# A change to a kernel

A Trainium2 kernel in raw Bass. Each change is traced through the code before it is run; then its result is given, and at the end why.

## The inputs

From the reference program:

~~~python
kernel_name = 'mk_adaln_d1_jaxref_r8_32c2e7'
~~~

The reference program's inputs, by name, type and shape:

~~~text
L0_attn_hidden_states: float32 [2, 1024, 256]
L0_attn_c_attn_w: float32 [256, 768]
L0_attn_c_attn_b: float32 [768]
L0_attn_c_proj_w: float32 [256, 256]
L0_attn_c_proj_b: float32 [256]
L0_attn_cam_gate: float32 [128]
L0_attn_cam_w0: float32 [1]
L0_attn_cam_w1: float32 [1]
L0_ffn_proj1: float32 [1024, 256]
L0_ffn_proj1_bias: float32 [1024]
L0_ffn_proj2: float32 [256, 1024]
L0_ffn_proj2_bias: float32 [256]
L0_ffn_gate_w: float32 [256, 8]
L0_c: float32 [2, 256]
L0_wmod: float32 [256, 1536]
~~~

## The kernel

This version passes the check below. Parts that the changes do not touch are left out, as marked.

~~~python
import concourse.bass as bass
from concourse import mybir
from contextlib import ExitStack
F32 = mybir.dt.float32
F32R = mybir.dt.float32r
ACT = mybir.ActivationFunctionType
ALU = mybir.AluOpType
AX = mybir.AxisListType
P = 128
B, S, E, H = 2, 1024, 256, 1024
DK = 128
EC, HC = E // P, H // P
T = S // P
HALF = 512
TH = HALF // P
QSCALE = 0.25
EPS = 1e-5
DEPTH = 0.5
NV = DK + E
UNITS = 2 * T
C_CT, C_BQ, C_BK, C_BVC, C_BV, C_GATE, C_B1, C_W0, C_W1 = 0, 4, 6, 8, 9, 11, 12, 20, 21
NCOLS = 22
def adaln_block_kernel(nc, x, cols, wmod, w_attn, wv_t, wp, rows, w1_t, w2_t, out):
    x_v = x.rearrange("b (t p) e -> p (b t) e", p=P)
# ... lines 25 to 27 left out
    with ctx:
        def sb(name, shape, dt=F32, scope=ctx):
            return scope.enter_context(nc.sbuf_tensor(name, shape, dt))
        def sem(name):
            return ctx.enter_context(nc.semaphore(name))
        x_all = sb("x_all", [P, B * T, E])
        ident = sb("ident", [P, P])
        cols_sb = sb("cols_sb", [P, NCOLS])
        exps = sb("exps", [P, EC * B + 1])
        sct = sb("sct", [P, EC, B])
        lw_arg = sb("lw_arg", [P, 1])
        lw_scaled = sb("lw_scaled", [P, 1])
        lw_scr = sb("lw_scr", [P, 1])
        bq_scaled = sb("bq_scaled", [P, EC])
        gate_bias = sb("gate_bias", [P, 1])
        minus_half = sb("minus_half", [P, TH])
        modc = sb("modc", [P, B, 8])
        gates = sb("gates", [P, B, 2, E])
        consts = sb("consts", [P, B, 2, E])
        wqk_hi, wqk_lo = (sb(f"wqk_{n}", [P, EC, 2 * E], F32R) for n in ("hi", "lo"))
        wv_hi, wv_lo = (sb(f"wv_{n}", [P, EC, NV], F32R) for n in ("hi", "lo"))
        w1_hi, w1_lo = (sb(f"w1_{n}", [P, EC, H], F32R) for n in ("hi", "lo"))
        w2_hi, w2_lo = (sb(f"w2_{n}", [P, HC, E], F32R) for n in ("hi", "lo"))
        bst = sb("bst", [P, T, 6])
        mv = sb("mv", [P, T, 2])
        ve = sb("ve", [P, T])
        rstd = sb("rstd", [P, T])
        xn = sb("xn", [P, TH, E])
        h32 = sb("h32", [P, 2, HALF])
        f32s = sb("f32s", [P, 3, HALF])
        q_hi, q_lo = (sb(f"q_{n}", [P, EC, S], F32R) for n in ("hi", "lo"))
        k_hi, k_lo = (sb(f"k_{n}", [P, EC, S], F32R) for n in ("hi", "lo"))
        v_hi, v_lo = (sb(f"v_{n}", [P, T, NV], F32R) for n in ("hi", "lo"))
# ... lines 61 to 70 left out
        ht_hi, ht_lo = (sb(f"ht_{n}", [P, EC, S], F32R) for n in ("hi", "lo"))
        with raw:
            wattn_raw = sb("wattn_raw", [P, EC, 3 * E], scope=raw)
            wvt_raw = sb("wvt_raw", [P, EC, E], scope=raw)
            wp_raw = sb("wp_raw", [P, EC, E], scope=raw)
            scb = sb("scb", [P, EC, B, P // B], scope=raw)
            bvb = sb("bvb", [P, EC, P], scope=raw)
# ... lines 78 to 81 left out
        pt_hi, pt_lo = (sb(f"pt_{n}", [P, 2, T, 2 * P], F32R) for n in ("hi", "lo"))
        gt_hi, gt_lo = (a[:, :, :, :].rearrange("p a t n -> p (a t n)")
                        .rearrange("p (h n) -> p h n", n=HALF) for a in (pt_hi, pt_lo))
        s_ps = [ctx.enter_context(nc.psum_tensor(f"s_ps{i}", [P, 2 * HALF], F32)) for i in range(2)]
        t_ps = [ctx.enter_context(nc.psum_tensor(f"t_ps{i}", [P, HALF], F32)) for i in range(2)]
        a_ps = [ctx.enter_context(nc.psum_tensor(f"a_ps{i}", [P, HALF], F32)) for i in range(2)]
        def s_bank(k):
            return s_ps[k // 2][:, (k % 2) * HALF:(k % 2 + 1) * HALF]
        def f(ap):
            return ap.bitcast(F32)
        cols_in, wmod1_in, wmod2_in, wqk_in, wv_in, wvt_in, wp_in, rows_in, w1_in, w2_in = (
            sem(n) for n in ("cols_in", "wmod1_in", "wmod2_in", "wqk_in", "wv_in", "wvt_in", "wp_in", "rows_in",
                             "w1_in", "w2_in"))
        x_in = [sem(f"x_in{i}") for i in range(2 * B)]
        const_ready, ident_ready, bias_ready, lw_ready, exps_ready, plus1_ready, recip_ready, sct_ready, silu_ready, \
            mod1_psum, mod2_psum, mod_copied, mod_ready, gate_psum, gate_copied, gates_spread, gate_abs, gate_sign, gate_floor, \
            wvp_psum, row_psum, row_added, const_other, consts_ready, wqk_hi_ready, wqk_lo_ready, \
# ... lines 99 to 109 left out
        bst_ready, mv_ready, ve_ready, rstd_ready = (
            [lsem(f"{name}{norm}_ready", 2) for norm in (1, 2)] for name in ("bst", "mv", "ve", "rstd"))
        xn_ready = lsem("xn_ready", 4)
        ht_psum = lsem("ht_psum", 8)
        h32_ready = lsem("h32_ready", 8)
        hhi_ready = lsem("hhi_ready", 8)
        hlo_ready = lsem("hlo_ready", 8)
        qk_psum = lsem("qk_psum", 8)
        qk32_ready = lsem("qk32_ready", 8)
        qkhi_ready = lsem("qkhi_ready", 8)
        qklo_ready = lsem("qklo_ready", 8)
        v_psum = lsem("v_psum", T)
# ... lines 122 to 149 left out
        def wait(eng, s, it, k):
            assert 1 <= k <= per[s]
            eng.wait_ge(s, it * per[s] + k)
        def mm3(o, st_hi, st_lo, mv_hi, mv_lo, first=True, last=True):
            nc.tensor.matmul(o, st_hi, mv_hi, start=first, stop=False)
            nc.tensor.matmul(o, st_hi, mv_lo, start=False, stop=False)
            return nc.tensor.matmul(o, st_lo, mv_hi, start=False, stop=last)
# ... lines 157 to 162 left out
        A_JOBS = [(0, "wvp", 0)]
# ... lines 164 to 168 left out
        A_READ_OUT = {"v": vlo_ready, "qk": qk32_ready, "ctx": tanh_ready, "pv": o1_ready, "f2": t2_ready,
                      "wvp": wv_lo_ready, "gate": gate_copied, "row": row_added}
        T_JOBS = []
        for b in range(B):
            if b == 0:
                T_JOBS += [(0, "mod", 0)]
            T_JOBS += [(b, "h", r) for r in range(4)]
            if b == 0:
                T_JOBS += [(0, "mod", 1)]
            T_JOBS += [(b, "p", n) for n in range(2 * UNITS)] + [(b, "h", r) for r in range(4, 8)]
        T_READ_OUT = {"h": h32_ready, "p": ptlo_ready, "mod": mod_copied}
        def a_bank(b, kind, k):
            return a_ps[A_JOBS.index((b, kind, k)) % 2]
        def t_bank(b, kind, k):
            return t_ps[T_JOBS.index((b, kind, k)) % 2]
        def read_out(jobs, signals, job):
            n = jobs.index(job)
            if n < 2:
                return None
            b, kind, k = jobs[n - 2]
            s = signals[kind]
            return s, b * per.get(s, 0) + k + 1
        def gelu_of(n):
            return prob[:, (n % 6) // 2, (n % 2) * HALF:(n % 2 + 1) * HALF]
        def own_half(b):
            return slice(b * P // B, (b + 1) * P // B)
        def other_half(b):
            return own_half(B - 1 - b)
        def add_result(eng, e, b, t):
            wait(eng, t2_ready, b, t + 1)
            wait(eng, x2c_ready, b, t + 1)
            xt = x_all[:, b * T + t, :]
            e.tensor_tensor(xt, xt, o1[:, t % 2, :], ALU.add).then_inc(y_ready, 1)
        QK_JOBS = [(0, 0), (2, 0), (2, 1), (0, 1), (1, 0), (3, 0), (1, 1), (3, 1)]
        block = ctx.enter_context(nc.Block())
        @block.sync
        def _(sp):
            def load_x(h):
                sp.dma_start(x_all[:, h * TH:(h + 1) * TH, :], x_v[:, h * TH:(h + 1) * TH, :]).then_inc(x_in[h], 16)
            wa = w_attn.rearrange("(c p) n -> p c n", p=P)
            wm = wmod.rearrange("(c p) n -> p c n", p=P)
            sp.dma_start(cols_sb[:, :], cols).then_inc(cols_in, 16)
            load_x(0)
            sp.dma_start(wmod1_raw[:, :, :], wm[:, :, 0:2 * E]).then_inc(wmod1_in, 16)
            sp.dma_start(wattn_raw[:, :, 0:2 * E], wa[:, :, 0:2 * E]).then_inc(wqk_in, 16)
            load_x(1)
            sp.dma_start(wvt_raw[:, :, :], wv_t.rearrange("(c p) n -> p c n", p=P)).then_inc(wvt_in, 16)
            sp.dma_start(wp_raw[:, :, :], wp.rearrange("(c p) n -> p c n", p=P)).then_inc(wp_in, 16)
            sp.dma_start(wattn_raw[:, :, 2 * E:3 * E], wa[:, :, 2 * E:3 * E]).then_inc(wv_in, 16)
            sp.dma_start(wmod2_raw[:, :, :], wm[:, :, 2 * E:6 * E]).then_inc(wmod2_in, 16)
            sp.dma_start(consts[:, 0, :, :].rearrange("p v n -> p (v n)"), rows.partition_broadcast(P))\
                .then_inc(rows_in, 16)
            load_x(2)
            load_x(3)
            sp.wait_ge(gate_floor, 2)
            for b in range(B):
                src = gate_own[own_half(b), :].rearrange("p (v n) -> p v n", v=2)
                for half in (own_half(b), other_half(b)):
                    sp.dma_start(gates[half, b, :, :], src).then_inc(gates_spread, 16)
            wait(sp, v_psum, 0, T)
            wait(sp, qk_psum, 0, 8)
            sp.dma_start(w1_raw[:, :, :], w1_t.rearrange("(c p) n -> p c n", p=P)).then_inc(w1_in, 16)
            sp.dma_start(w2_raw[:, :, :], w2_t.rearrange("(c p) n -> p c n", p=P)).then_inc(w2_in, 16)
            for b in range(B):
                for t in range(T):
                    wait(sp, y_ready, b, t + 1)
                    sp.dma_start(out_v[:, b * T + t, :], x_all[:, b * T + t, :]).then_inc(y_out, 16)
            sp.wait_ge(y_out, 16 * B * T)
        @block.gpsimd
        def _(pool):
            G = nc.gpsimd
            G.memset(ident[:, :], 0.0).then_inc(const_ready, 1)
            G.memset(minus_half[:, :], -0.5).then_inc(const_ready, 1)
            pool.wait_ge(const_ready, 2)
            G.affine_select(out=ident[:, :], in_=ident[:, :], compare_op=ALU.not_equal, fill=1.0,
                            base=0, pattern=[[-1, P]], channel_multiplier=1).then_inc(ident_ready, 1)
            def inv_std(b, n):
                h = slice((n % 2) * TH, (n % 2 + 1) * TH)
                wait(pool, ve_ready[n // 2], b, n % 2 + 1)
                G.tensor_tensor(rstd[:, h], ve[:, h], minus_half[:, :], ALU.pow).then_inc(rstd_ready[n // 2], 1)
            def divide_by_sum(b, u):
                wait(pool, rinv_ready, b, u + 1)
                G.tensor_scalar(prob[:, u % 3, :], prob[:, u % 3, :], rinv[:, u:u + 1], 1.0,
                                ALU.mult, ALU.mult).then_inc(pnorm_ready, 1)
            def split_ffn(n):
                src, hi, lo, arrived = (w1_raw, w1_hi, w1_lo, w1_in) if n < 4 else (w2_raw, w2_hi, w2_lo, w2_in)
# ... lines 255 to 274 left out
            def floor_gates():
# ... lines 276 to 280 left out
                G.tensor_scalar(gate_own, gate_own, 4.0, 0.5, ALU.mult, ALU.max).then_inc(gate_floor, 1)
                pool.wait_ge(gate_floor, 1)
                G.tensor_tensor(gate_own, gate_own, gate_sgn, ALU.mult).then_inc(gate_floor, 1)
            def finish_consts():
                pool.wait_ge(row_added, 1)
                pool.wait_ge(gates_spread, 16 * 2 * B)
                G.tensor_tensor(consts[:, 1, :, :], consts[:, 0, :, :], gates[:, 1, :, :], ALU.mult).then_inc(const_other, 1)
                pool.wait_ge(const_other, 1)
                G.tensor_tensor(consts[:, 0, :, :], consts[:, 0, :, :], gates[:, 0, :, :], ALU.mult).then_inc(consts_ready, 1)
            inv_std(0, 0)
            pool.wait_ge(wqk_hi_ready, 1)
            G.tensor_tensor(wqk_lo[:, :, :], wattn_raw[:, :, 0:2 * E], f(wqk_hi[:, :, :]), ALU.subtract)\
                .then_inc(wqk_lo_ready, 1)
            inv_std(0, 1)
            for b in range(B):
                for s in range(UNITS):
                    if s < T:
# ... lines 298 to 330 left out
        def _(act):
            A = nc.scalar.activation
            act.wait_ge(cols_in, 16)
            A(exps[:, 0:EC * B], cols_sb[:, C_CT:C_CT + EC * B], ACT.Exp, scale=-1.0).then_inc(exps_ready, 1)
            act.wait_ge(lw_ready, 1)
            A(exps[:, EC * B:EC * B + 1], lw_arg[:, :], ACT.Exp, scale=-1.0).then_inc(exps_ready, 1)
            act.wait_ge(wqk_in, 16)
            A(wqk_hi[:, :, :], wattn_raw[:, :, 0:2 * E], ACT.Copy).then_inc(wqk_hi_ready, 1)
            def affine(b, r):
                wait(act, ht_psum, b, r + 1)
                if r >= 2 or b:
                    act.wait_ge(hlo_ready, b * 8 + r - 1)
                act.wait_ge(mod_ready, 1 + r // 4)
                v = 4 * (r // 4) + r % 2
                A(h32[:, r % 2, :], t_bank(b, "h", r)[:, :], ACT.Identity,
                  scale=modc[:, b, v + 2:v + 3], bias=modc[:, b, v:v + 1]).then_inc(h32_ready, 1)
            def qk_bias(b, j):
                m, h = QK_JOBS[j]
                wait(act, qk_psum, b, j + 1)
                if j >= 3:
                    wait(act, qklo_ready, b, j - 2)
                src = s_bank(j) if j < 4 else a_bank(b, "qk", j)[:, :]
                if m < 2:
                    a = A(f32s[:, j % 3, :], src, ACT.Identity, scale=QSCALE, bias=bq_scaled[:, m:m + 1])
                else:
                    a = A(f32s[:, j % 3, :], src, ACT.Identity, bias=cols_sb[:, C_BK + m - 2:C_BK + m - 1])
                a.then_inc(qk32_ready, 1)
            def v_high(b, t):
                wait(act, v_psum, b, t + 1)
                A(v_hi[:, t, :], a_bank(b, "v", t)[:, 0:NV], ACT.Copy).then_inc(vhi_ready, 1)
            def prob_high(b, u):
                for g in range(2):
                    wait(act, t_psum, b, 2 * u + g + 1)
                    if b == 0 and u == 0:
                        act.wait_ge(wv_lo_ready, 1)
                    A(pt_hi[:, (u // 2) % 2, 4 * g:4 * g + 4, (u % 2) * P:(u % 2 + 1) * P],
                      t_bank(b, "p", 2 * u + g)[:, :].rearrange("p (t n) -> p t n", n=P),
                      ACT.Copy).then_inc(pthi_ready, 1)
            def softmax_exp(b, u):
                wait(act, nmax_ready, b, u + 1)
                if b and u < 3:
                    wait(act, glo_ready, b - 1, 2 * HC)
                if u >= 3:
                    wait(act, t_psum, b, 2 * (u - 2))
                A(prob[:, u % 3, :], s_ps[u % 2][:, :], ACT.Exp, bias=nmax[:, u:u + 1],
                  accum_out=rsum[:, u:u + 1]).then_inc(exp_ready, 1)
# ... lines 377 to 385 left out
            def gelu(b, n):
                wait(act, f1_psum, b, n + 1)
                if n >= 6:
                    wait(act, glo_ready, b, n - 5)
                A(gelu_of(n), s_bank(n % 4), ACT.Gelu,
                  bias=cols_sb[:, C_B1 + n % HC:C_B1 + n % HC + 1]).then_inc(gelu_ready, 1)
                wait(act, gelu_ready, b, n + 1)
                A(gt_hi[:, n % HC, :], gelu_of(n), ACT.Copy).then_inc(ghi_ready, 1)
            affine(0, 0)
            affine(0, 1)
            for b in range(B):
                if b == 0:
                    act.wait_ge(wv_in, 16)
                    A(wv_hi[:, :, 0:DK], wattn_raw[:, :, 2 * E:2 * E + DK], ACT.Copy)
                    act.wait_ge(wvp_psum, 1)
                    A(wv_hi[:, :, DK:NV], a_bank(0, "wvp", 0)[:, :].rearrange("p (c n) -> p c n", c=EC), ACT.Copy)\
                        .then_inc(wv_hi_ready, 1)
                    affine(0, 2)
                    affine(0, 3)
                for j in range(0 if b == 0 else 1, 4):
                    qk_bias(b, j)
                    if j >= 1:
                        v_high(b, j - 1)
                for s in range(UNITS + 2):
                    if s >= 2:
# ... lines 411 to 440 left out
        @block.vector
        def _(dve):
            V = nc.vector
            dve.wait_ge(cols_in, 16)
            V.tensor_scalar(lw_arg[:, :], cols_sb[:, C_W1:C_W1 + 1], DEPTH, cols_sb[:, C_W0:C_W0 + 1],
                            ALU.mult, ALU.add).then_inc(lw_ready, 1)
            V.tensor_scalar(bq_scaled[:, :], cols_sb[:, C_BQ:C_BQ + 2], QSCALE, None, ALU.mult)
            V.tensor_tensor(gate_bias[:, :], cols_sb[:, C_BVC:C_BVC + 1], cols_sb[:, C_GATE:C_GATE + 1], ALU.mult)
            V.tensor_copy(bvb[:, :, :], cols_sb[:, C_BV:C_BV + 2].rearrange("p (c a) -> p c a", a=1)
                          .to_broadcast([P, EC, P])).then_inc(bias_ready, 1)
            dve.wait_ge(exps_ready, 2)
            V.tensor_scalar(exps[:, :], exps[:, :], 1.0, None, ALU.add).then_inc(plus1_ready, 1)
            dve.wait_ge(plus1_ready, 1)
            V.reciprocal(exps[:, :], exps[:, :]).then_inc(recip_ready, 1)
            dve.wait_ge(recip_ready, 1)
            V.tensor_tensor(sct[:, :, :], cols_sb[:, C_CT:C_CT + EC * B].rearrange("p (c b) -> p c b", b=B),
                            exps[:, 0:EC * B].rearrange("p (c b) -> p c b", b=B), ALU.mult).then_inc(sct_ready, 1)
            V.tensor_scalar(lw_scaled[:, :], exps[:, EC * B:EC * B + 1], QSCALE, None, ALU.mult)
            dve.wait_ge(sct_ready, 1)
            V.tensor_copy(scb[:, :, :, :].rearrange("p c b n -> p (c b) n"),
                          sct[:, :, :].rearrange("p c b -> p (c b)").rearrange("p (m a) -> p m a", a=1)
                          .to_broadcast([P, EC * B, P // B])).then_inc(silu_ready, 1)
            def norm_stats(b, n):
                h = n % 2
                if n < 2:
                    dve.wait_ge(x_in[2 * b + h], 16)
                for t in range(h * TH, (h + 1) * TH):
                    if n >= 2:
                        wait(dve, x2_ready, b, t + 1)
                    last = V.bn_stats(bst[:, t, :], x_all[:, b * T + t, :])
                last.then_inc(bst_ready[n // 2], 1)
                wait(dve, bst_ready[n // 2], b, n % 2 + 1)
                for t in range(h * TH, (h + 1) * TH):
                    last = V.bn_aggr(mv[:, t, :], bst[:, t, :])
                last.then_inc(mv_ready[n // 2], 1)
                wait(dve, mv_ready[n // 2], b, n % 2 + 1)
                V.tensor_scalar(ve[:, h * TH:(h + 1) * TH], mv[:, h * TH:(h + 1) * TH, 1], EPS, None, ALU.add)\
                    .then_inc(ve_ready[n // 2], 1)
            def norm_apply(b, n):
                h = n % 2
                wait(dve, rstd_ready[n // 2], b, n % 2 + 1)
                if n or b:
                    dve.wait_ge(ht_psum, b * 8 + 2 * n)
                for t in range(TH):
                    j = h * TH + t
                    last = V.tensor_scalar(xn[:, t, :], x_all[:, b * T + j, :], mv[:, j, 0:1], rstd[:, j:j + 1],
                                           ALU.subtract, ALU.mult)
                last.then_inc(xn_ready, 1)
            def h_split(b, r):
                h, c = (r // 2) % 2, r % 2
                wait(dve, h32_ready, b, r + 1)
                if b == 0 and r == 4:
                    dve.wait_ge(wffn_lo, 8)
                dst = (slice(None), c, slice(h * HALF, (h + 1) * HALF))
                V.tensor_copy(ht_hi[dst], h32[:, r % 2, :]).then_inc(hhi_ready, 1)
                wait(dve, hhi_ready, b, r + 1)
                V.tensor_tensor(ht_lo[dst], h32[:, r % 2, :], f(ht_hi[dst]), ALU.subtract).then_inc(hlo_ready, 1)
            def qk_split(b, j):
                m, h = QK_JOBS[j]
                hi, lo = (q_hi, q_lo) if m < 2 else (k_hi, k_lo)
                dst = (slice(None), m % 2, slice(h * HALF, (h + 1) * HALF))
                wait(dve, qk32_ready, b, j + 1)
                V.tensor_copy(hi[dst], f32s[:, j % 3, :]).then_inc(qkhi_ready, 1)
                wait(dve, qkhi_ready, b, j + 1)
                V.tensor_tensor(lo[dst], f32s[:, j % 3, :], f(hi[dst]), ALU.subtract).then_inc(qklo_ready, 1)
            def v_low(b, t):
                wait(dve, vhi_ready, b, t + 1)
                V.tensor_tensor(v_lo[:, t, :], a_bank(b, "v", t)[:, 0:NV], f(v_hi[:, t, :]), ALU.subtract)\
                    .then_inc(vlo_ready, 1)
# ... lines 510 to 554 left out
            def mod_columns(n):
                dve.wait_ge((mod1_psum, mod2_psum)[n], 1)
                V.tensor_copy(modc[:, :, 4 * n:4 * n + 4],
                              t_bank(0, "mod", n)[:, 0:8].rearrange("p (b v) -> p b v", b=B)).then_inc(mod_copied, 1)
                dve.wait_ge(mod_copied, n + 1)
                c = modc[:, :, 4 * n + 2:4 * n + 4]
                V.tensor_scalar(c, c, 1.0, None, ALU.add).then_inc(mod_ready, 1)
            norm_stats(0, 0)
            norm_apply(0, 0)
            mod_columns(0)
            norm_stats(0, 1)
            h_split(0, 0)
            h_split(0, 1)
            norm_apply(0, 1)
            for b in range(B):
                if b == 0:
                    dve.wait_ge(wv_hi_ready, 1)
                    V.tensor_tensor(wv_lo[:, :, 0:DK], wattn_raw[:, :, 2 * E:2 * E + DK], f(wv_hi[:, :, 0:DK]), ALU.subtract)
                    V.tensor_tensor(wv_lo[:, :, DK:NV], a_bank(0, "wvp", 0)[:, :].rearrange("p (c n) -> p c n", c=EC),
                                    f(wv_hi[:, :, DK:NV]), ALU.subtract).then_inc(wv_lo_ready, 1)
                    h_split(0, 2)
                    h_split(0, 3)
                for j in range(0 if b == 0 else 1, 4):
                    qk_split(b, j)
                    if j >= 1:
                        v_low(b, j - 1)
                for s in range(UNITS + 2):
                    if s < UNITS:
# ... lines 583 to 647 left out
        def _(pe):
            M = nc.tensor.matmul
            def a_free(b, kind, k):
                if (w := read_out(A_JOBS, A_READ_OUT, (b, kind, k))) is not None:
                    pe.wait_ge(*w)
            def t_free(b, kind, k):
                if (w := read_out(T_JOBS, T_READ_OUT, (b, kind, k))) is not None:
                    pe.wait_ge(*w)
            def modulation(n):
                pe.wait_ge((wmod1_in, wmod2_in)[n], 16)
                pe.wait_ge(sct_ready, 1)
                t_free(0, "mod", n)
                o = t_bank(0, "mod", n)[:, 0:8].rearrange("p (b v) -> p b v", b=B)
                for v in range(4):
                    w, col = (wmod1_raw, v * P) if n == 0 else (wmod2_raw, E + v * P)
                    for k in range(EC):
                        last = M(o[:, :, v], w[:, k, col:col + P], sct[:, k, :], start=k == 0, stop=k == EC - 1)
                last.then_inc((mod1_psum, mod2_psum)[n], 1)
            def gate_rows():
                pe.wait_ge(wmod2_in, 16)
                pe.wait_ge(silu_ready, 1)
                a_free(0, "gate", 0)
                for v, col in enumerate((0, 3 * E)):
                    for k in range(EC):
                        last = M(a_bank(0, "gate", 0)[:, v * E:(v + 1) * E],
                                 scb[:, k, :, :].rearrange("p b n -> p (b n)"), wmod2_raw[:, k, col:col + E],
                                 start=k == 0, stop=k == EC - 1)
                last.then_inc(gate_psum, 1)
            def fold_projection():
                pe.wait_ge(wvt_in, 16)
                pe.wait_ge(wp_in, 16)
                o = a_bank(0, "wvp", 0)
                for m in range(EC):
                    for k in range(EC):
                        last = M(o[:, m * E:(m + 1) * E], wvt_raw[:, k, m * P:(m + 1) * P], wp_raw[:, k, :],
                                 start=k == 0, stop=k == EC - 1)
                last.then_inc(wvp_psum, 1)
            def bias_row():
                pe.wait_ge(bias_ready, 1)
# ... lines 687 to 690 left out
            def h_transpose(b, r):
                wait(pe, xn_ready, b, r // 2 + 1)
                t_free(b, "h", r)
                c = r % 2
                for t in range(TH):
                    last = nc.tensor.transpose(t_bank(b, "h", r)[:, t * P:(t + 1) * P], xn[:, t, c * P:(c + 1) * P],
                                               ident[:, :])
                last.then_inc(ht_psum, 1)
            def qk_project(b, j):
                m, h = QK_JOBS[j]
                if j < 4:
                    wait(pe, hlo_ready, b, 2 * h + 2)
                    if b:
                        wait(pe, gelu_ready, b - 1, 2 * HC - 3 + j)
                    o = s_bank(j)
                else:
                    a_free(b, "qk", j)
                    o = a_bank(b, "qk", j)[:, :]
                n = slice(h * HALF, (h + 1) * HALF)
                for k in range(EC):
                    last = mm3(o, wqk_hi[:, k, m * P:(m + 1) * P], wqk_lo[:, k, m * P:(m + 1) * P],
                               ht_hi[:, k, n], ht_lo[:, k, n], k == 0, k == EC - 1)
                last.then_inc(qk_psum, 1)
            def v_project(b, t):
                wait(pe, hlo_ready, b, 2 * (t // TH) + 2)
                a_free(b, "v", t)
                n = slice(t * P, (t + 1) * P)
                for k in range(EC):
                    last = mm3(a_bank(b, "v", t)[:, 0:NV], ht_hi[:, k, n], ht_lo[:, k, n], wv_hi[:, k, :],
                               wv_lo[:, k, :], k == 0, k == EC - 1)
                last.then_inc(v_psum, 1)
            def scores(b, u):
                n = slice((u % T) * P, (u % T + 1) * P)
                if u == 0:
                    wait(pe, qklo_ready, b, 3)
                if u == 2:
                    wait(pe, qklo_ready, b, 4)
                if u == 1:
                    wait(pe, qk32_ready, b, 4)
                if u >= 2:
                    wait(pe, exp_ready, b, u - 1)
                if u == T:
                    wait(pe, qklo_ready, b, 8)
                if u >= T and u % 2 == 0:
                    wait(pe, qplo_ready, b, (u - T) // 2 + 1)
# ... lines 736 to 782 left out
            def ffn_down(b, i, c0, c1):
# ... lines 784 to 786 left out
                for c in range(c0, c1):
                    if i % TH == 0:
                        wait(pe, glo_ready, b, (i // TH) * HC + c + 1)
                    last = mm3(a_bank(b, "f2", i)[:, 0:E], gt_hi[:, c, n], gt_lo[:, c, n], w2_hi[:, c, :],
                               w2_lo[:, c, :], c == 0, c == HC - 1)
                if c1 == HC:
                    last.then_inc(f2_psum, 1)
            modulation(0)
            pe.wait_ge(ident_ready, 1)
            h_transpose(0, 0)
            h_transpose(0, 1)
            fold_projection()
            pe.wait_ge(wqk_lo_ready, 1)
            qk_project(0, 0)
            h_transpose(0, 2)
            h_transpose(0, 3)
            for b in range(B):
                for j in range(1, 4):
                    qk_project(b, j)
                    if b == 0 and j == 1:
                        pe.wait_ge(wv_lo_ready, 1)
                    if j >= 1:
                        v_project(b, j - 1)
                for s in range(UNITS + 2):
                    if s < UNITS:
# ... lines 812 to 860 left out
def kernel(L0_attn_hidden_states, L0_attn_c_attn_w, L0_attn_c_attn_b, L0_attn_c_proj_w, L0_attn_c_proj_b,
# ... lines 862 to 873 left out
        np.broadcast_to(np.asarray(L0_attn_cam_w0), (P, 1)), np.broadcast_to(np.asarray(L0_attn_cam_w1), (P, 1))], axis=1)
# ... lines 875 to 888 left out
    args = [nc.dram_tensor(n, a.shape, mybir.dt.from_np(a.dtype), kind="ExternalInput").ap() for n, a in arrays.items()]
    out = nc.dram_tensor("out", (B, S, E), F32, kind="ExternalOutput").ap()
# ... lines 891 to 894 left out
~~~

## The check

Each version is built for the chip and then run in the instruction-level simulator with its race detector on. The run must end, and the outputs must be finite and agree with the reference within bounds. A version can fail by a data race, a semaphore race, a deadlock, NaN or inf, wrong values, a read of memory that it has not written, or a refusal by the build. The simulator fills memory that was never written with NaN and refuses most reads of bytes that still belong to an earlier tile.

## Change 1, to the kernel above

~~~diff
--- before.py
+++ after.py
@@ -92,7 +92,10 @@
         cols_in, wmod1_in, wmod2_in, wqk_in, wv_in, wvt_in, wp_in, rows_in, w1_in, w2_in = (
             sem(n) for n in ("cols_in", "wmod1_in", "wmod2_in", "wqk_in", "wv_in", "wvt_in", "wp_in", "rows_in",
                              "w1_in", "w2_in"))
-        x_in = [sem(f"x_in{i}") for i in range(2 * B)]
+        x_in = [sem(f"x_in{i}") for i in range(TH + 2)]
+        warm_ready, wv_raw_hi, wv_raw_lo = (sem(n) for n in ("warm_ready", "wv_raw_hi", "wv_raw_lo"))
+        bst_first, mv_first, ve_first, rstd_first, xn_first = (
+            sem(n) for n in ("bst_first", "mv_first", "ve_first", "rstd_first", "xn_first"))
         const_ready, ident_ready, bias_ready, lw_ready, exps_ready, plus1_ready, recip_ready, sct_ready, silu_ready, \
             mod1_psum, mod2_psum, mod_copied, mod_ready, gate_psum, gate_copied, gates_spread, gate_abs, gate_sign, gate_floor, \
             wvp_psum, row_psum, row_added, const_other, consts_ready, wqk_hi_ready, wqk_lo_ready, \
@@ -170,8 +173,6 @@
                       "wvp": wv_lo_ready, "gate": gate_copied, "row": row_added}
         T_JOBS = []
         for b in range(B):
-            if b == 0:
-                T_JOBS += [(0, "mod", 0)]
             T_JOBS += [(b, "h", r) for r in range(4)]
             if b == 0:
                 T_JOBS += [(0, "mod", 1)]
@@ -186,7 +187,7 @@
             if n < 2:
                 return None
             b, kind, k = jobs[n - 2]
-            s = signals[kind]
+            s = hlo_ready if (b, kind) == (0, "h") and k < 4 else signals[kind]
             return s, b * per.get(s, 0) + k + 1
         def gelu_of(n):
             return prob[:, (n % 6) // 2, (n % 2) * HALF:(n % 2 + 1) * HALF]
@@ -203,23 +204,25 @@
         block = ctx.enter_context(nc.Block())
         @block.sync
         def _(sp):
-            def load_x(h):
-                sp.dma_start(x_all[:, h * TH:(h + 1) * TH, :], x_v[:, h * TH:(h + 1) * TH, :]).then_inc(x_in[h], 16)
+            def load_x(i, t, n):
+                sp.dma_start(x_all[:, t:t + n, :], x_v[:, t:t + n, :]).then_inc(x_in[i], 16)
             wa = w_attn.rearrange("(c p) n -> p c n", p=P)
             wm = wmod.rearrange("(c p) n -> p c n", p=P)
+            load_x(0, 0, 2)
             sp.dma_start(cols_sb[:, :], cols).then_inc(cols_in, 16)
-            load_x(0)
+            load_x(1, 2, 2)
             sp.dma_start(wmod1_raw[:, :, :], wm[:, :, 0:2 * E]).then_inc(wmod1_in, 16)
             sp.dma_start(wattn_raw[:, :, 0:2 * E], wa[:, :, 0:2 * E]).then_inc(wqk_in, 16)
-            load_x(1)
             sp.dma_start(wvt_raw[:, :, :], wv_t.rearrange("(c p) n -> p c n", p=P)).then_inc(wvt_in, 16)
             sp.dma_start(wp_raw[:, :, :], wp.rearrange("(c p) n -> p c n", p=P)).then_inc(wp_in, 16)
+            load_x(2, 4, 2)
+            load_x(3, 6, 2)
             sp.dma_start(wattn_raw[:, :, 2 * E:3 * E], wa[:, :, 2 * E:3 * E]).then_inc(wv_in, 16)
             sp.dma_start(wmod2_raw[:, :, :], wm[:, :, 2 * E:6 * E]).then_inc(wmod2_in, 16)
             sp.dma_start(consts[:, 0, :, :].rearrange("p v n -> p (v n)"), rows.partition_broadcast(P))\
                 .then_inc(rows_in, 16)
-            load_x(2)
-            load_x(3)
+            load_x(4, T, TH)
+            load_x(5, T + TH, TH)
             sp.wait_ge(gate_floor, 2)
             for b in range(B):
                 src = gate_own[own_half(b), :].rearrange("p (v n) -> p v n", v=2)
@@ -242,6 +245,29 @@
             pool.wait_ge(const_ready, 2)
             G.affine_select(out=ident[:, :], in_=ident[:, :], compare_op=ALU.not_equal, fill=1.0,
                             base=0, pattern=[[-1, P]], channel_multiplier=1).then_inc(ident_ready, 1)
+            pool.wait_ge(cols_in, 16)
+            G.tensor_scalar(lw_arg[:, :], cols_sb[:, C_W1:C_W1 + 1], DEPTH, cols_sb[:, C_W0:C_W0 + 1],
+                            ALU.mult, ALU.add).then_inc(lw_ready, 1)
+            G.tensor_scalar(bq_scaled[:, :], cols_sb[:, C_BQ:C_BQ + 2], QSCALE, 1.0, ALU.mult, ALU.mult)
+            G.tensor_tensor(gate_bias[:, :], cols_sb[:, C_BVC:C_BVC + 1], cols_sb[:, C_GATE:C_GATE + 1], ALU.mult)
+            pool.wait_ge(exps_ready, 2)
+            G.tensor_scalar(exps[:, :], exps[:, :], 1.0, 1.0, ALU.add, ALU.mult).then_inc(plus1_ready, 1)
+            pool.wait_ge(recip_ready, 1)
+            G.tensor_tensor(sct[:, :, :], cols_sb[:, C_CT:C_CT + EC * B].rearrange("p (c b) -> p c b", b=B),
+                            exps[:, 0:EC * B].rearrange("p (c b) -> p c b", b=B), ALU.mult).then_inc(sct_ready, 1)
+            G.tensor_scalar(lw_scaled[:, :], exps[:, EC * B:EC * B + 1], QSCALE, 1.0, ALU.mult, ALU.mult)
+            def inv_std_pair(h, g):
+                n = slice(h * TH + 2 * g, h * TH + 2 * g + 2)
+                pool.wait_ge(ve_ready[0] if g else ve_first, h + 1)
+                G.tensor_tensor(rstd[:, n], ve[:, n], minus_half[:, 0:2], ALU.pow)\
+                    .then_inc(rstd_ready[0] if g else rstd_first, 1)
+            def wqk_low(i):
+                pool.wait_ge(wqk_hi_ready, i + 1)
+                for k in range(EC):
+                    src, hi, lo = (a[:, k, :].rearrange("p (v m n) -> p v m n", m=EC, n=P)[:, :, i, :]
+                                   for a in (wattn_raw[:, :, 0:2 * E], wqk_hi, wqk_lo))
+                    last = G.tensor_tensor(lo, src, f(hi), ALU.subtract)
+                last.then_inc(wqk_lo_ready, 1)
             def inv_std(b, n):
                 h = slice((n % 2) * TH, (n % 2 + 1) * TH)
                 wait(pool, ve_ready[n // 2], b, n % 2 + 1)
@@ -287,11 +313,22 @@
                 G.tensor_tensor(consts[:, 1, :, :], consts[:, 0, :, :], gates[:, 1, :, :], ALU.mult).then_inc(const_other, 1)
                 pool.wait_ge(const_other, 1)
                 G.tensor_tensor(consts[:, 0, :, :], consts[:, 0, :, :], gates[:, 0, :, :], ALU.mult).then_inc(consts_ready, 1)
-            inv_std(0, 0)
-            pool.wait_ge(wqk_hi_ready, 1)
-            G.tensor_tensor(wqk_lo[:, :, :], wattn_raw[:, :, 0:2 * E], f(wqk_hi[:, :, :]), ALU.subtract)\
-                .then_inc(wqk_lo_ready, 1)
-            inv_std(0, 1)
+            inv_std_pair(0, 0)
+            inv_std_pair(0, 1)
+            wqk_low(0)
+            G.tensor_copy(bvb[:, :, :], cols_sb[:, C_BV:C_BV + 2].rearrange("p (c a) -> p c a", a=1)
+                          .to_broadcast([P, EC, P])).then_inc(bias_ready, 1)
+            pool.wait_ge(sct_ready, 1)
+            G.tensor_copy(scb[:, :, :, :].rearrange("p c b n -> p (c b) n"),
+                          sct[:, :, :].rearrange("p c b -> p (c b)").rearrange("p (m a) -> p m a", a=1)
+                          .to_broadcast([P, EC * B, P // B])).then_inc(silu_ready, 1)
+            pool.wait_ge(wv_raw_hi, 1)
+            G.tensor_tensor(wv_lo[:, :, 0:DK], wattn_raw[:, :, 2 * E:2 * E + DK], f(wv_hi[:, :, 0:DK]), ALU.subtract)\
+                .then_inc(wv_raw_lo, 1)
+            inv_std_pair(1, 0)
+            inv_std_pair(1, 1)
+            wait(pool, xn_ready, 0, 2)
+            wqk_low(1)
             for b in range(B):
                 for s in range(UNITS):
                     if s < T:
@@ -334,8 +371,12 @@
             A(exps[:, 0:EC * B], cols_sb[:, C_CT:C_CT + EC * B], ACT.Exp, scale=-1.0).then_inc(exps_ready, 1)
             act.wait_ge(lw_ready, 1)
             A(exps[:, EC * B:EC * B + 1], lw_arg[:, :], ACT.Exp, scale=-1.0).then_inc(exps_ready, 1)
-            act.wait_ge(wqk_in, 16)
-            A(wqk_hi[:, :, :], wattn_raw[:, :, 0:2 * E], ACT.Copy).then_inc(wqk_hi_ready, 1)
+            def wqk_high(i):
+                for k in range(EC):
+                    src, hi = (a[:, k, :].rearrange("p (v m n) -> p v m n", m=EC, n=P)[:, :, i, :]
+                               for a in (wattn_raw[:, :, 0:2 * E], wqk_hi))
+                    last = A(hi, src, ACT.Copy)
+                last.then_inc(wqk_hi_ready, 1)
             def affine(b, r):
                 wait(act, ht_psum, b, r + 1)
                 if r >= 2 or b:
@@ -344,6 +385,13 @@
                 v = 4 * (r // 4) + r % 2
                 A(h32[:, r % 2, :], t_bank(b, "h", r)[:, :], ACT.Identity,
                   scale=modc[:, b, v + 2:v + 3], bias=modc[:, b, v:v + 1]).then_inc(h32_ready, 1)
+            def h_high(r):
+                if r < 2:
+                    wait(act, ht_psum, 0, r + 1)
+                    act.wait_ge(mod_ready, 1)
+                c, n = r % 2, slice(r // 2 * HALF, (r // 2 + 1) * HALF)
+                A(ht_hi[:, c, n], t_bank(0, "h", r)[:, :], ACT.Identity,
+                  scale=modc[:, 0, c + 2:c + 3], bias=modc[:, 0, c:c + 1]).then_inc(hhi_ready, 1)
             def qk_bias(b, j):
                 m, h = QK_JOBS[j]
                 wait(act, qk_psum, b, j + 1)
@@ -355,6 +403,11 @@
                 else:
                     a = A(f32s[:, j % 3, :], src, ACT.Identity, bias=cols_sb[:, C_BK + m - 2:C_BK + m - 1])
                 a.then_inc(qk32_ready, 1)
+            def qk_high(j):
+                m, h = QK_JOBS[j]
+                scale, bias = (QSCALE, bq_scaled[:, m:m + 1]) if m < 2 else (1.0, cols_sb[:, C_BK + m - 2:C_BK + m - 1])
+                A((q_hi if m < 2 else k_hi)[:, m % 2, h * HALF:(h + 1) * HALF], s_bank(j), ACT.Identity,
+                  scale=scale, bias=bias).then_inc(qkhi_ready, 1)
             def v_high(b, t):
                 wait(act, v_psum, b, t + 1)
                 A(v_hi[:, t, :], a_bank(b, "v", t)[:, 0:NV], ACT.Copy).then_inc(vhi_ready, 1)
@@ -363,6 +416,7 @@
                     wait(act, t_psum, b, 2 * u + g + 1)
                     if b == 0 and u == 0:
                         act.wait_ge(wv_lo_ready, 1)
+                        act.wait_ge(wqk_lo_ready, 2)
                     A(pt_hi[:, (u // 2) % 2, 4 * g:4 * g + 4, (u % 2) * P:(u % 2 + 1) * P],
                       t_bank(b, "p", 2 * u + g)[:, :].rearrange("p (t n) -> p t n", n=P),
                       ACT.Copy).then_inc(pthi_ready, 1)
@@ -391,20 +445,35 @@
                   bias=cols_sb[:, C_B1 + n % HC:C_B1 + n % HC + 1]).then_inc(gelu_ready, 1)
                 wait(act, gelu_ready, b, n + 1)
                 A(gt_hi[:, n % HC, :], gelu_of(n), ACT.Copy).then_inc(ghi_ready, 1)
-            affine(0, 0)
-            affine(0, 1)
+            act.wait_ge(wqk_in, 16)
+            wqk_high(0)
+            h_high(0)
+            h_high(1)
+            wqk_high(1)
+            act.wait_ge(wv_in, 16)
+            A(wv_hi[:, :, 0:DK], wattn_raw[:, :, 2 * E:2 * E + DK], ACT.Copy).then_inc(wv_raw_hi, 1)
+            act.wait_ge(wvp_psum, 1)
+            A(wv_hi[:, :, DK:NV], a_bank(0, "wvp", 0)[:, :].rearrange("p (c n) -> p c n", c=EC), ACT.Copy)\
+                .then_inc(wv_hi_ready, 1)
+            qk_bias(0, 0)
+            qk_high(0)
+            qk_bias(0, 1)
+            v_high(0, 0)
+            qk_high(1)
+            affine(0, 2)
+            affine(0, 3)
+            v_high(0, 1)
+            h_high(2)
+            h_high(3)
+            v_high(0, 2)
             for b in range(B):
                 if b == 0:
-                    act.wait_ge(wv_in, 16)
-                    A(wv_hi[:, :, 0:DK], wattn_raw[:, :, 2 * E:2 * E + DK], ACT.Copy)
-                    act.wait_ge(wvp_psum, 1)
-                    A(wv_hi[:, :, DK:NV], a_bank(0, "wvp", 0)[:, :].rearrange("p (c n) -> p c n", c=EC), ACT.Copy)\
-                        .then_inc(wv_hi_ready, 1)
-                    affine(0, 2)
-                    affine(0, 3)
-                for j in range(0 if b == 0 else 1, 4):
-                    qk_bias(b, j)
-                    if j >= 1:
+                    for j in range(2, 4):
+                        qk_bias(b, j)
+                        qk_high(j)
+                else:
+                    for j in range(1, 4):
+                        qk_bias(b, j)
                         v_high(b, j - 1)
                 for s in range(UNITS + 2):
                     if s >= 2:
@@ -441,29 +510,53 @@
         @block.vector
         def _(dve):
             V = nc.vector
-            dve.wait_ge(cols_in, 16)
-            V.tensor_scalar(lw_arg[:, :], cols_sb[:, C_W1:C_W1 + 1], DEPTH, cols_sb[:, C_W0:C_W0 + 1],
-                            ALU.mult, ALU.add).then_inc(lw_ready, 1)
-            V.tensor_scalar(bq_scaled[:, :], cols_sb[:, C_BQ:C_BQ + 2], QSCALE, None, ALU.mult)
-            V.tensor_tensor(gate_bias[:, :], cols_sb[:, C_BVC:C_BVC + 1], cols_sb[:, C_GATE:C_GATE + 1], ALU.mult)
-            V.tensor_copy(bvb[:, :, :], cols_sb[:, C_BV:C_BV + 2].rearrange("p (c a) -> p c a", a=1)
-                          .to_broadcast([P, EC, P])).then_inc(bias_ready, 1)
-            dve.wait_ge(exps_ready, 2)
-            V.tensor_scalar(exps[:, :], exps[:, :], 1.0, None, ALU.add).then_inc(plus1_ready, 1)
-            dve.wait_ge(plus1_ready, 1)
-            V.reciprocal(exps[:, :], exps[:, :]).then_inc(recip_ready, 1)
-            dve.wait_ge(recip_ready, 1)
-            V.tensor_tensor(sct[:, :, :], cols_sb[:, C_CT:C_CT + EC * B].rearrange("p (c b) -> p c b", b=B),
-                            exps[:, 0:EC * B].rearrange("p (c b) -> p c b", b=B), ALU.mult).then_inc(sct_ready, 1)
-            V.tensor_scalar(lw_scaled[:, :], exps[:, EC * B:EC * B + 1], QSCALE, None, ALU.mult)
-            dve.wait_ge(sct_ready, 1)
-            V.tensor_copy(scb[:, :, :, :].rearrange("p c b n -> p (c b) n"),
-                          sct[:, :, :].rearrange("p c b -> p (c b)").rearrange("p (m a) -> p m a", a=1)
-                          .to_broadcast([P, EC * B, P // B])).then_inc(silu_ready, 1)
+            V.memset(f32s[:, 0, :], 0.0).then_inc(warm_ready, 1)
+            def pair_stats(h, g):
+                t0 = h * TH + 2 * g
+                dve.wait_ge(x_in[2 * h + g], 16)
+                for t in range(t0, t0 + 2):
+                    last = V.bn_stats(bst[:, t, :], x_all[:, t, :])
+                last.then_inc(bst_ready[0] if g else bst_first, 1)
+                dve.wait_ge(bst_ready[0] if g else bst_first, h + 1)
+                for t in range(t0, t0 + 2):
+                    last = V.bn_aggr(mv[:, t, :], bst[:, t, :])
+                last.then_inc(mv_ready[0] if g else mv_first, 1)
+                if h == 0 and g == 0:
+                    dve.wait_ge(plus1_ready, 1)
+                    V.reciprocal(exps[:, :], exps[:, :]).then_inc(recip_ready, 1)
+                dve.wait_ge(mv_ready[0] if g else mv_first, h + 1)
+                V.tensor_scalar(ve[:, t0:t0 + 2], mv[:, t0:t0 + 2, 1], EPS, None, ALU.add)\
+                    .then_inc(ve_ready[0] if g else ve_first, 1)
+            def pair_norm(h, g):
+                t0 = h * TH + 2 * g
+                dve.wait_ge(rstd_ready[0] if g else rstd_first, h + 1)
+                if h and g == 0:
+                    dve.wait_ge(ht_psum, 2)
+                for t in range(t0, t0 + 2):
+                    last = V.tensor_scalar(xn[:, t % TH, :], x_all[:, t, :], mv[:, t, 0:1], rstd[:, t:t + 1],
+                                           ALU.subtract, ALU.mult)
+                last.then_inc(xn_ready if g else xn_first, 1)
+            def h_full(r):
+                wait(dve, ht_psum, 0, r + 1)
+                dve.wait_ge(mod_ready, 1)
+                V.tensor_scalar(h32[:, r, :], t_bank(0, "h", r)[:, :], modc[:, 0, r + 2:r + 3], modc[:, 0, r:r + 1],
+                                ALU.mult, ALU.add).then_inc(h32_ready, 1)
+            def h_low(r):
+                wait(dve, h32_ready, 0, r + 1)
+                wait(dve, hhi_ready, 0, r + 1)
+                dst = (slice(None), r % 2, slice(r // 2 * HALF, (r // 2 + 1) * HALF))
+                V.tensor_tensor(ht_lo[dst], h32[:, r % 2, :], f(ht_hi[dst]), ALU.subtract).then_inc(hlo_ready, 1)
+            def qk_low(j):
+                m, h = QK_JOBS[j]
+                hi, lo = (q_hi, q_lo) if m < 2 else (k_hi, k_lo)
+                dst = (slice(None), m % 2, slice(h * HALF, (h + 1) * HALF))
+                wait(dve, qk32_ready, 0, j + 1)
+                wait(dve, qkhi_ready, 0, j + 1)
+                V.tensor_tensor(lo[dst], f32s[:, j % 3, :], f(hi[dst]), ALU.subtract).then_inc(qklo_ready, 1)
             def norm_stats(b, n):
                 h = n % 2
                 if n < 2:
-                    dve.wait_ge(x_in[2 * b + h], 16)
+                    dve.wait_ge(x_in[TH + h], 16)
                 for t in range(h * TH, (h + 1) * TH):
                     if n >= 2:
                         wait(dve, x2_ready, b, t + 1)
@@ -555,28 +648,41 @@
             def mod_columns(n):
                 dve.wait_ge((mod1_psum, mod2_psum)[n], 1)
                 V.tensor_copy(modc[:, :, 4 * n:4 * n + 4],
-                              t_bank(0, "mod", n)[:, 0:8].rearrange("p (b v) -> p b v", b=B)).then_inc(mod_copied, 1)
+                              (t_bank(0, "mod", 1) if n else s_bank(3))[:, 0:8].rearrange("p (b v) -> p b v", b=B))\
+                    .then_inc(mod_copied, 1)
                 dve.wait_ge(mod_copied, n + 1)
                 c = modc[:, :, 4 * n + 2:4 * n + 4]
                 V.tensor_scalar(c, c, 1.0, None, ALU.add).then_inc(mod_ready, 1)
-            norm_stats(0, 0)
-            norm_apply(0, 0)
+            pair_stats(0, 0)
+            pair_stats(0, 1)
+            pair_norm(0, 0)
+            pair_norm(0, 1)
             mod_columns(0)
-            norm_stats(0, 1)
-            h_split(0, 0)
-            h_split(0, 1)
-            norm_apply(0, 1)
+            h_full(0)
+            h_full(1)
+            h_low(0)
+            h_low(1)
+            pair_stats(1, 0)
+            pair_stats(1, 1)
+            dve.wait_ge(wv_hi_ready, 1)
+            V.tensor_tensor(wv_lo[:, :, DK:NV], a_bank(0, "wvp", 0)[:, :].rearrange("p (c n) -> p c n", c=EC),
+                            f(wv_hi[:, :, DK:NV]), ALU.subtract).then_inc(wv_lo_ready, 1)
+            pair_norm(1, 0)
+            pair_norm(1, 1)
+            qk_low(0)
+            v_low(0, 0)
+            qk_low(1)
+            v_low(0, 1)
+            h_low(2)
+            h_low(3)
+            v_low(0, 2)
             for b in range(B):
                 if b == 0:
-                    dve.wait_ge(wv_hi_ready, 1)
-                    V.tensor_tensor(wv_lo[:, :, 0:DK], wattn_raw[:, :, 2 * E:2 * E + DK], f(wv_hi[:, :, 0:DK]), ALU.subtract)
-                    V.tensor_tensor(wv_lo[:, :, DK:NV], a_bank(0, "wvp", 0)[:, :].rearrange("p (c n) -> p c n", c=EC),
-                                    f(wv_hi[:, :, DK:NV]), ALU.subtract).then_inc(wv_lo_ready, 1)
-                    h_split(0, 2)
-                    h_split(0, 3)
-                for j in range(0 if b == 0 else 1, 4):
-                    qk_split(b, j)
-                    if j >= 1:
+                    qk_low(2)
+                    qk_low(3)
+                else:
+                    for j in range(1, 4):
+                        qk_split(b, j)
                         v_low(b, j - 1)
                 for s in range(UNITS + 2):
                     if s < UNITS:
@@ -656,8 +762,9 @@
             def modulation(n):
                 pe.wait_ge((wmod1_in, wmod2_in)[n], 16)
                 pe.wait_ge(sct_ready, 1)
-                t_free(0, "mod", n)
-                o = t_bank(0, "mod", n)[:, 0:8].rearrange("p (b v) -> p b v", b=B)
+                if n:
+                    t_free(0, "mod", n)
+                o = (t_bank(0, "mod", 1) if n else s_bank(3))[:, 0:8].rearrange("p (b v) -> p b v", b=B)
                 for v in range(4):
                     w, col = (wmod1_raw, v * P) if n == 0 else (wmod2_raw, E + v * P)
                     for k in range(EC):
@@ -673,6 +780,39 @@
                                  scb[:, k, :, :].rearrange("p b n -> p (b n)"), wmod2_raw[:, k, col:col + E],
                                  start=k == 0, stop=k == EC - 1)
                 last.then_inc(gate_psum, 1)
+            def warm_up(n):
+                pe.wait_ge(warm_ready, 1)
+                for _ in range(n):
+                    M(s_bank(2)[:, 0:2 * P], f32s[:, 0, 0:P], f32s[:, 0, 0:2 * P], start=True, stop=True)
+            def pair_transpose(g):
+                pe.wait_ge(xn_ready if g else xn_first, 1)
+                for r in range(EC):
+                    for t in range(2 * g, 2 * g + 2):
+                        last = nc.tensor.transpose(t_bank(0, "h", r)[:, t * P:(t + 1) * P],
+                                                   xn[:, t, r * P:(r + 1) * P], ident[:, :])
+                    if g:
+                        last.then_inc(ht_psum, 1)
+            def first_high():
+                n = slice(0, HALF)
+                wcol = [slice(QK_JOBS[j][0] * P, (QK_JOBS[j][0] + 1) * P) for j in range(2)]
+                pe.wait_ge(wqk_hi_ready, 1)
+                for k in range(EC):
+                    wait(pe, hhi_ready, 0, k + 1)
+                    for j in range(2):
+                        M(s_bank(j), wqk_hi[:, k, wcol[j]], ht_hi[:, k, n], start=k == 0, stop=False)
+                pe.wait_ge(wqk_lo_ready, 1)
+                for k in range(EC):
+                    for j in range(2):
+                        M(s_bank(j), wqk_lo[:, k, wcol[j]], ht_hi[:, k, n], start=False, stop=False)
+            def first_low():
+                n = slice(0, HALF)
+                for k in range(EC):
+                    wait(pe, hlo_ready, 0, k + 1)
+                    for j in range(2):
+                        m = QK_JOBS[j][0]
+                        last = M(s_bank(j), wqk_hi[:, k, m * P:(m + 1) * P], ht_lo[:, k, n], start=False, stop=k == EC - 1)
+                        if k == EC - 1:
+                            last.then_inc(qk_psum, 1)
             def fold_projection():
                 pe.wait_ge(wvt_in, 16)
                 pe.wait_ge(wp_in, 16)
@@ -702,15 +842,31 @@
                     wait(pe, hlo_ready, b, 2 * h + 2)
                     if b:
                         wait(pe, gelu_ready, b - 1, 2 * HC - 3 + j)
+                    elif j == 3:
+                        pe.wait_ge(mod_copied, 1)
                     o = s_bank(j)
                 else:
                     a_free(b, "qk", j)
+                    if b == 0 and j == 4:
+                        pe.wait_ge(wqk_lo_ready, 2)
                     o = a_bank(b, "qk", j)[:, :]
                 n = slice(h * HALF, (h + 1) * HALF)
                 for k in range(EC):
                     last = mm3(o, wqk_hi[:, k, m * P:(m + 1) * P], wqk_lo[:, k, m * P:(m + 1) * P],
                                ht_hi[:, k, n], ht_lo[:, k, n], k == 0, k == EC - 1)
                 last.then_inc(qk_psum, 1)
+            def first_value():
+                a_free(0, "v", 0)
+                n, o = slice(0, P), a_bank(0, "v", 0)[:, 0:NV]
+                pe.wait_ge(wv_hi_ready, 1)
+                for k in range(EC):
+                    M(o, ht_hi[:, k, n], wv_hi[:, k, :], start=k == 0, stop=False)
+                    M(o, ht_lo[:, k, n], wv_hi[:, k, :], start=False, stop=False)
+                pe.wait_ge(wv_raw_lo, 1)
+                pe.wait_ge(wv_lo_ready, 1)
+                for k in range(EC):
+                    last = M(o, ht_hi[:, k, n], wv_lo[:, k, :], start=False, stop=k == EC - 1)
+                last.then_inc(v_psum, 1)
             def v_project(b, t):
                 wait(pe, hlo_ready, b, 2 * (t // TH) + 2)
                 a_free(b, "v", t)
@@ -726,7 +882,7 @@
                 if u == 2:
                     wait(pe, qklo_ready, b, 4)
                 if u == 1:
-                    wait(pe, qk32_ready, b, 4)
+                    wait(pe, qk32_ready if b else qkhi_ready, b, 4)
                 if u >= 2:
                     wait(pe, exp_ready, b, u - 1)
                 if u == T:
@@ -791,21 +947,26 @@
                                w2_lo[:, c, :], c == 0, c == HC - 1)
                 if c1 == HC:
                     last.then_inc(f2_psum, 1)
+            warm_up(9)
             modulation(0)
             pe.wait_ge(ident_ready, 1)
-            h_transpose(0, 0)
-            h_transpose(0, 1)
+            pair_transpose(0)
+            pair_transpose(1)
+            first_high()
             fold_projection()
-            pe.wait_ge(wqk_lo_ready, 1)
-            qk_project(0, 0)
+            first_low()
+            first_value()
+            v_project(0, 1)
             h_transpose(0, 2)
             h_transpose(0, 3)
+            v_project(0, 2)
             for b in range(B):
-                for j in range(1, 4):
-                    qk_project(b, j)
-                    if b == 0 and j == 1:
-                        pe.wait_ge(wv_lo_ready, 1)
-                    if j >= 1:
+                if b == 0:
+                    qk_project(b, 2)
+                    qk_project(b, 3)
+                else:
+                    for j in range(1, 4):
+                        qk_project(b, j)
                         v_project(b, j - 1)
                 for s in range(UNITS + 2):
                     if s < UNITS:
~~~

### Trace

1. The hunks, in order.
 - Semaphores: `x_in` becomes `TH + 2` = 6; `warm_ready`, `wv_raw_hi`, `wv_raw_lo` and five `*_first` are new.
 - `T_JOBS` drops (0,"mod",0); `read_out` uses `hlo_ready` for b=0 "h" k<4.
 - Sync: x for batch 0 arrives in four pairs, batch 1 in two halves.
 - Pool: takes lw_arg, bq_scaled, gate_bias, exps+1, sct, lw_scaled, bvb, scb, paired rstd, wqk_lo in two parts, and wv_lo[0:DK].
 - ACT: wqk_hi in two parts, `h_high`, `qk_high`, new prelude order, and an extra wait in `prob_high`.
 - DVE: memset of f32s[0], `pair_stats`, `pair_norm`, `h_full`, `h_low`, `qk_low`, new order; mod 0 is read from s_bank(3).
 - PE: warm-up into s_bank(2), mod 0 into s_bank(3), `pair_transpose`, `first_high`, `first_low`, `first_value`, waits in `qk_project` and `scores`.

2. Loads. Pairs (h,g) wait on x_in[2h+g], 0..3, for tiles 0–1, 2–3, 4–5, 6–7. `norm_stats(1, n)` waits `x_in[TH + h]`, 4 or 5, matching `load_x(4, T, TH)` and `load_x(5, T + TH, TH)`. Every index is below 6, and each semaphore has one DMA.

3. Start chain. Pool waits `cols_in`, writes lw_arg, and raises lw_ready. ACT's second Exp brings exps_ready to 2. Pool adds 1, DVE waits plus1_ready and takes the reciprocal, and Pool waits recip_ready for sct. DVE reaches the reciprocal after needing only x_in[0], and Pool waits on DVE for nothing earlier. There is no cycle. The scb copy waits sct_ready before its same-engine read. Does ACT read bq_scaled too early? `qk_bias(0,0)` waits qk_psum, and PE got there through sct_ready, raised by a later Pool instruction. Each core serves its own partitions in order, and all eight must finish the later instruction; this closes it. lw_scaled and bvb are followed by Pool signals; the readers of lw_scaled are left out.

4. Operand legality. Pool touches only SBUF in the new lines: wqk, wv[0:DK], cols and exps are all SBUF. The wvp part, which lives in PSUM, stays on DVE. The warm-up multiplies fp32 [P,128] by [P,256] into 256 columns, within one bank. f32s[0] is zeroed by DVE first, and PE waits warm_ready. ACT overwrites f32s[0] in qk_bias(0,0) after qk_psum 1, which PE signals after the warm-up.

5. Statistics. `bst_first` goes 1 (h=0), 2 (h=1); `bst_ready[0]` likewise for g=1. The waits are `h + 1`. For b=1, `wait(dve, bst_ready[0], 1, 1)` asks 2+1=3, still right, as per is 2 and two increments came from batch 0. mv, ve, rstd match. xn_ready reaches 2 after pair_norm(1,1). pair_norm(1,0) reuses xn[0:2] after `dve.wait_ge(ht_psum, 2)`, raised by pair_transpose(1) for r=0 and r=1, after all four column blocks. xn_first's second increment comes after that point, so PE's wait for 1 cannot be met by it.

6. wqk parts. 2E=512 factors as v=2, m=2, n=128; i=0 covers column blocks 0 and 2, i=1 blocks 1 and 3. QK_JOBS 0..3 use m=0,2,2,0: part 0 only. Job 4 uses m=1 and waits `wqk_lo_ready, 2`, which implies the high part through `wqk_hi_ready, i + 1`. Raw memory reused by pt_hi: prob_high waits wqk_lo_ready 2 and wv_lo_ready 1; Pool's wv_lo[0:DK] read precedes wqk_low(1) on Pool. That closes the reuse of wattn_raw.

7. T banks. The indices are h0..h3 = 0..3 (banks 0,1,0,1), mod1 = 4, p0 = 5, p1 = 6. h2 waits hlo 1, h3 hlo 2, mod1 hlo 3, p0 hlo 4, p1 mod_copied 2. Each h bank now has two reads, ACT's `h_high` and a producer of h32. `h_low` waits both h32_ready and hhi_ready before raising hlo_ready, so no transpose overwrites a bank still being read.

8. Do ACT and DVE collide on t_bank? `h_full(0)` and `h_high(0)` both wait ht_psum 1 and mod_ready 1, then read t_ps[0], and nothing orders the two reads. The Trainium skill's PSUM page says two engines reading one bank × quadrant together also raise a collision on silicon. Neither access changes memory, so an ordinary happens-before race needs a writer that is absent here. Whether the simulator reports a read against a read is not settled by the code. This stays open as the main risk. For r=2,3 both reads are on ACT, and the a-bank reads remain ordered by vhi_ready and wv_hi_ready.

9. Semaphores raised by two engines. h32_ready: DVE raises 1 and 2; ACT's affine(0,2) follows ht_psum 3, which needs xn_ready 2, which DVE signals after h_low(1) waited h32 2. hhi_ready: ACT raises 1..4, DVE continues with h_split(0,4) after h_low(3) waited 4. qkhi_ready: ACT 1..4, then DVE's qk_split after qk_low(3). The counts cannot be met by the wrong increment.

10. PSUM of the s banks. mod 0 goes to s_bank(3); qk_project(0,3) waits mod_copied 1. s_bank(2) holds only warm-up results until qk_project(0,2) restarts it with start=True. first_high and first_low keep groups open in banks 0 and 1, separate banks, so one start clears nothing of the other. fold_projection writes a_ps[0]. The sums hold hi·hi, lo·hi and hi·lo for both k. scores u=0 waits qklo 3, and each qk_low waited both reads; u=1 waits qkhi 4, ACT's last read of s_bank(3).

11. Values. first_value adds ht_hi·wv_hi, ht_lo·wv_hi, ht_hi·wv_lo, waiting wv_raw_lo and wv_lo_ready before the last. h32 from DVE and ht_hi from ACT may differ in final rounding, yet `ht_lo` subtracts the actual ht_hi, so the pair stays consistent. qk_high uses the scale and bias of qk_bias.

12. Deadlock.
 - PE: first_high (hhi 2, wqk_lo 1), fold, first_low, v0, v1, h2, h3 (xn 2), v2 (vlo 1 by the bank alternation), qk 2, 3.
 - ACT: h_high 0–1, wv_raw_hi, wvp, qk 0, v_high 0, affine 2–3, v_high 1, h_high 2–3, v_high 2.
 - DVE: wv_lo, pair_norm(1), qk_low 0, v_low 0, qk_low 1, v_low 1, h_low 2–3, v_low 2.
 - Pool: wv_raw_lo before inv_std_pair(1,·), fed by ACT before fold's result is needed.

 affine 2 needs hlo 1 and ht_psum 3; pair_norm(1,1) precedes every DVE wait on ACT's later work. Each wait points backwards, so the prelude drains. The A_JOBS tail, per table and fillers are left out.

13. Weighing. All read-after-write, overwrite and count questions closed. The riskiest new access is the double read of t_bank by `h_full` and `h_high`; reuse of the bank is closed by `wait(dve, hhi_ready, 0, r + 1)` before hlo_ready, while the unordered reads leave a possible bank conflict as the only rival. A pass is the likelier result.

Verdict before the run: it passes the check (chance of passing: 66 in 100).

### Result

The version failed with a data race.

~~~text
PsumBankConflict: PSUM bank conflict (core 0): DVE READ(t_ps0) and the earlier Activation READ(t_ps0) both use PSUM bank 4, partitions 0-31, and nothing orders them: the earlier instruction is Activation instruction #5 and engine DVE is only synchronized with Activation instructions through #2.
Prior Instruction I-426 : ACT Activation wait:S[mod_ready]>=1 out=[dt.float32r@ht_hi_set:[[2048, 128], [1, 512]]] in=[dt.float32@t_ps0_set:[[512, 128], [1, 512]], dt.float32@modc_set:[[16, 128], [1, 1]], dt.float32@modc_set+2:[[16, 128], [1, 1]], 0] func=ActivationFunctionType.Identity  update:S[hhi_ready]++1
Current Instruction I-1001 : DVE TensorScalarPtr wait:S[mod_ready]>=1 out=[dt.float32@h32_set:[[1024, 128], [1, 512]]] in=[dt.float32@t_ps0_set:[[512, 128], [1, 512]], dt.float32@modc_set+2:[[16, 128], [1, 1]], dt.float32@modc_set:[[16, 128], [1, 1]]] op0=AluOpType.mult reverse0=False op1=AluOpType.add reverse1=False apply_transpose=False is_tensor_scalar_addr=False is_scalar_tensor_tensor=False is_tensor_tensor_scan=False negate_second_output=False  update:S[h32_ready]++1
~~~

## Trying a fix

Step 8 found it. The message's prior I-426 is ACT's `h_high(0)` and its current I-1001 is DVE's `h_full(0)`, both reading `t_ps0`, bank 4. The repair must order each such pair, so `h_full` now waits for ACT's `hhi_ready`; `r = 1` on `t_ps[1]` is mended too.

~~~diff
--- before.py
+++ after.py
@@ -539,4 +539,5 @@
             def h_full(r):
                 wait(dve, ht_psum, 0, r + 1)
+                wait(dve, hhi_ready, 0, r + 1)
                 dve.wait_ge(mod_ready, 1)
                 V.tensor_scalar(h32[:, r, :], t_bank(0, "h", r)[:, :], modc[:, 0, r + 2:r + 3], modc[:, 0, r:r + 1],
~~~

The wait puts ACT's read of each bank before DVE's. ACT's `h_high(0)` and `h_high(1)` need only the transposes, the loads and `mod_ready` 1, which `mod_columns(0)` raises before `h_full`, so no cycle forms. Counts 1 and 2 come only from ACT, and `h_low` already asked for them. The remaining risk is a second fault that the early stop hid, in the reordered prelude or in left-out lines; a pass is likelier. Chance of passing: 80 in 100.

The patched version passed the check.

The run confirms that the added wait closes the conflict and that no second fault appears in the check; the patched version was not run on a chip. It cures the fault. It gives up the overlap of `h_high(r)` with `h_full(r)`. The forecast does not name ACT's earlier `act.wait_ge(lw_ready, 1)`, which Pool raises after `cols_in`; `mod_ready` 1 already rests on it through `exps_ready` 2 and `sct_ready`, so no cycle follows. The printed code shows no other place to mend.

## Why change 1 failed

The rule that decides is about access, not about data: the Trainium skill's PSUM page has two engines on one bank and quadrant collide, reads against reads included, and the check asks for an order between them. Before change 1 the one reader of an "h" bank was ACT's `affine`; DVE's `h_split` took `h32` from SBUF.

A run on a chip would be harmed if the reads overlap, which the shared release makes likely: that page measured status 1004 and wrong data for a ScalarE read with a VectorE read. This kernel on a chip is not run.

The trace in hindsight. Step 8 found the exact pair and cited the right rule, then discounted it: "Neither access changes memory, so an ordinary happens-before race needs a writer that is absent here." The cited page covers two reads. Both functions' waits were printed and no edge joined them, so the missing order was certain. Step 13 then called it only a "possible bank conflict".

Step 7 stopped at the reuse of the bank: `h_low` waiting both signals protects the next transpose, not the two reads from each other.

To carry over. When a change adds a second engine's read of a PSUM bank, look for an order between the two readers themselves, by one semaphore edge or a chain of them; a shared wait on the producer does not order them, and unordered reads of one bank and quadrant by two engines count as a conflict.
